# A change to a kernel

A Trainium2 kernel in Tile for eight cores. Each change is traced through the code before it is run; then its result is given, and at the end why.

## The inputs

From the reference program:

~~~python
kernel_name = 'mk_rec_standalone_d1_rec_r8_585824'
_drawn_inputs = setup_float32
def setup_float32(seed: int=0):
    np.random.seed(seed)
    _w = jnp.asarray
    def _rec_inputs():
        import jax
        import jax.numpy as jnp
        _rk = jax.random.key(0)
        r_x = -0.000154596 + 0.999967 * jax.random.normal(jax.random.fold_in(_rk, 1), (2048, 64, 128), jnp.float32)
        return r_x
    r_x = _rec_inputs()
    def _L0_rec_setup():
        import jax, jax.numpy as jnp
        import numpy as np
        B, F, E = (2048, 64, 128)
        ATT_D, HEADS = (32, 4)
        def _split_heads(t):
            b, f, _ = t.shape
            return t.reshape(b, f, HEADS, ATT_D).transpose(2, 0, 1, 3)
        key = jax.random.key(0)
        k0, k1, k2, k3, k4 = jax.random.split(key, 5)
        return {'x': jax.random.normal(k0, (B, F, E), dtype=jnp.float32), 'W_query': jax.random.normal(k1, (E, ATT_D * HEADS), dtype=jnp.float32) * 0.05, 'W_key': jax.random.normal(k2, (E, ATT_D * HEADS), dtype=jnp.float32) * 0.05, 'W_value': jax.random.normal(k3, (E, ATT_D * HEADS), dtype=jnp.float32) * 0.05, 'W_res': jax.random.normal(k4, (E, ATT_D * HEADS), dtype=jnp.float32) * 0.05}
    _L0_rec_all = _L0_rec_setup()
    _L0_rec_in = {k: v for k, v in _L0_rec_all.items() if k in ('W_query', 'W_key', 'W_value', 'W_res')}
    del _L0_rec_all
    return {'r_x': r_x, 'L0_rec_W_query': _L0_rec_in['W_query'], 'L0_rec_W_key': _L0_rec_in['W_key'], 'L0_rec_W_value': _L0_rec_in['W_value'], 'L0_rec_W_res': _L0_rec_in['W_res']}
def setup_float32(seed=0):
    import zlib
    import numpy as np
    out = dict(_drawn_inputs(seed))
    spreads = {}
    factors = {}
    for name, (base, spread) in spreads.items():
        noise = np.random.default_rng([zlib.crc32(name.encode()), seed]).standard_normal(out[name].shape)
        drawn = base * np.exp(spread * noise) if base else spread * noise
        out[name] = jnp.asarray(drawn.astype(out[name].dtype))
    for name, factor in factors.items():
        out[name] = (out[name] * factor).astype(out[name].dtype)
    return out
def setup_inputs():
    return {k: jnp.asarray(v).astype(jnp.bfloat16) for k, v in setup_float32(0).items()}
~~~

## The kernel

This version passes the check below.

~~~python
from concourse import bass, mybir
from concourse.libnrt import ArmIdentity
from concourse.kernels.custom_comms.operand import get_peer_info
from concourse.masks import make_identity
BF = mybir.dt.bfloat16
F32 = mybir.dt.float32
ACT = mybir.ActivationFunctionType
ALU = mybir.AluOpType
ENG = mybir.EngineType
NG = 16
NU = 2 * NG
CH = [[u] for u in range(NU)]
NC = len(CH)
CHUNK_OF = {u: c for c, us in enumerate(CH) for u in us}
S = 16
XPRE = 8
XLAG = 4
CRED = S // 2
XREM = 12
NF = 4
PAIR = 32
NCR = (NC - S) // CRED
CRED_AT = {12: (0, (1, 2, 3, 4)), 14: (0, (5, 6, 7)), 18: (1, (1, 2, 3, 4)), 20: (1, (5, 6, 7))}
_pa = {}
def peer(a, b):
    if not _pa:
        for k in range(128):
            arm = ArmIdentity(k, n=128)
            _pa[arm.logical] = arm.pa
    return get_peer_info(_pa[a], _pa[b])
def near_of(base):
    runs = [[], []]
    for r in range(1, 8):
        k = 0 if bin(peer(base + r, base).peer_dma_mask).count("1") == 16 else 1
        if runs[k] and runs[k][-1][1] == r:
            runs[k][-1][1] = r + 1
        else:
            runs[k].append([r, r + 1])
    return runs
def lanes(base, runs):
    return sum(bin(peer(base + r, base).peer_dma_mask).count("1") for a, b in runs for r in range(a, b))
def x_sender(base, g):
    near = [r for a, b in near_of(base)[0] for r in range(a, b)] or list(range(1, 8))
    return near[(g - XREM) % len(near)]
ORDER = """
W.4 T.0.0 W.1 TE.0.A T.1.1 Q.0.2 TEa.1.D K.0.3 TEb.1.D QE.0.A V.0.0 KE.0.A QM1.0 QYa.1.1 QYb.1.1 QM0.0 VE.0.A
T.2.2 S.0 QBa.1.A TE.2.D VB.0 QBb.1.A Ka.1.3 EX.0 Kb.1.3 V.1.0 KEa.1.D QXa.1.1 KEb.1.D QXb.1.1 K.2.2 QAa.1.D
VE.1.A AV.0 QAb.1.D KE.2.A Sa.1 VB.1 F0.0 Sb.1 EXa.1 R.0.3 F1a.0 Q.2.0 F1b.0 EXb.1 V.2.1 F2a.0 QE.2.A AVa.1
F2b.0 T.3.2 F3a.0 VE.2.A AVb.1 F3b.0 QM1.2 R.1.3 TE.3.A QM0.2 T.4.0 VB.2 F0.1 S.2 F1a.1 TE.4.A K.3.1 F1b.1
EX.2 Q.3.2 F2a.1 QY.4.0 F2b.1 F3a.1 QE.3.A F3b.1 AV.2 KE.3.A R.2.3 QM1.3 V.3.2 F0.2 QB.4.A QM0.3 K.4.1 F1a.2
VE.3.A S.3 F1b.2 KE.4.A T.5.0 F2a.2 VB.3 V.4.2 F2b.2 EX.3 QX.4.1 F3a.2 F3b.2 T.6.3 VE.4.D QA.4.A AV.3 TE.5.A
VB.4 R.3.2 F0.3 S.4 TE.6.A F1a.3 Q.5.1 F1b.3 EX.4 K.5.0 F2a.3 V.5.3 F2b.3 QE.5.A F3a.3 F3b.3 AV.4 KE.5.A R.4.2
QM1.5 Q.6.1 F0.4 VE.5.A QM0.5 K.6.0 F1a.4 QE.6.A S.5 VB.5 F1b.4 KE.6.A T.7.3 F2a.4 V.6.1 F2b.4 EX.5 R.5.0
F3a.4 F3b.4 T.8.2 QM1.6 QM0.6 TE.7.A AV.5 VE.6.D TE.8.A S.6 F0.5 Q.7.3 VB.6 F1a.5 EX.6 K.7.1 F1b.5 V.7.2 F2a.5
QE.7.A F2b.5 AV.6 F3a.5 KE.7.A F3b.5 R.6.0 QM1.7 Q.8.3 VE.7.A F0.6 QM0.7 K.8.1 F1a.6 QE.8.A S.7 VB.7 F1b.6
KE.8.A T.9.2 F2a.6 V.8.3 F2b.6 EX.7 R.7.1 F3a.6 F3b.6 T.10.0 QM1.8 QM0.8 TE.9.A AV.7 VE.8.D TE.10.A S.8 F0.7
Q.9.2 VB.8 F1a.7 EX.8 K.9.3 F1b.7 V.9.0 F2a.7 QE.9.A F2b.7 AV.8 F3a.7 KE.9.A F3b.7 R.8.1 QM1.9 VE.9.A Q.10.2
F0.8 QM0.9 K.10.3 F1a.8 QE.10.A S.9 VB.9 F1b.8 KE.10.A T.11.0 F2a.8 V.10.2 F2b.8 EX.9 R.9.3 F3a.8 F3b.8 T.12.1
QM1.10 QM0.10 TE.11.A AV.9 VE.10.D TE.12.A S.10 F0.9 Q.11.0 VB.10 F1a.9 EX.10 K.11.2 F1b.9 V.11.1 F2a.9
QE.11.A F2b.9 AV.10 F3a.9 KE.11.A F3b.9 Q.12.3 QM1.11 VE.11.A F0.10 R.10.0 QM0.11 K.12.2 F1a.10 QE.12.A S.11
VB.11 F1b.10 KE.12.A T.13.1 F2a.10 V.12.3 EX.11 F2b.10 R.11.2 F3a.10 F3b.10 T.14.0 QM1.12 QM0.12 TE.13.A AV.11
VE.12.D TE.14.A S.12 F0.11 Q.13.1 VB.12 EX.12 F1a.11 K.13.3 F1b.11 V.13.0 F2a.11 QE.13.A F2b.11 AV.12 F3a.11
KE.13.A F3b.11 R.12.2 QM1.13 VE.13.A Q.14.1 F0.12 QM0.13 K.14.3 F1.12 QE.14.A S.13 VB.13 KE.14.A T.15.0 F2.12
V.14.1 EX.13 R.13.3 QM1.14 T.16.2 F3.12 QM0.14 TE.15.A VE.14.D AV.13 TE.16.A S.14 F0.13 Q.15.0 VB.14 F1.13
EX.14 K.15.1 V.15.2 F2.13 QE.15.A AV.14 F3.13 KE.15.A R.14.3 QM1.15 Q.16.0 F0.14 VE.15.A QM0.15 K.16.1 F1.14
QE.16.A S.15 VB.15 KE.16.A T.17.2 F2.14 V.16.0 EX.15 R.15.1 QM1.16 T.18.3 F3.14 QM0.16 TE.17.A VE.16.D AV.15
TE.18.A S.16 F0.15 Q.17.2 VB.16 F1.15 EX.16 K.17.0 V.17.3 F2.15 QE.17.A AV.16 F3.15 KE.17.A R.16.1 QM1.17
Q.18.2 F0.16 VE.17.A QM0.17 K.18.0 F1.16 QE.18.A S.17 VB.17 KE.18.A T.19.3 F2.16 V.18.2 EX.17 R.17.0 QM1.18
T.20.1 F3.16 QM0.18 TE.19.A VE.18.D AV.17 TE.20.A S.18 F0.17 Q.19.3 VB.18 F1.17 EX.18 K.19.2 V.19.1 F2.17
QE.19.A AV.18 F3.17 KE.19.A R.18.0 QM1.19 Q.20.3 F0.18 VE.19.A QM0.19 K.20.2 F1.18 QE.20.A S.19 VB.19 KE.20.A
T.21.1 F2.18 V.20.3 EX.19 R.19.2 QM1.20 T.22.0 F3.18 QM0.20 TE.21.A VE.20.D AV.19 TE.22.A S.20 F0.19 Q.21.1
VB.20 F1.19 EX.20 K.21.3 V.21.0 F2.19 QE.21.A AV.20 F3.19 KE.21.A R.20.2 QM1.21 Q.22.1 F0.20 VE.21.A QM0.21
K.22.3 F1.20 QE.22.A S.21 VB.21 KE.22.A T.23.0 F2.20 V.22.1 EX.21 R.21.3 QM1.22 T.24.2 F3.20 QM0.22 TE.23.A
VE.22.D AV.21 TE.24.A S.22 F0.21 Q.23.0 VB.22 F1.21 EX.22 K.23.1 V.23.2 F2.21 QE.23.A AV.22 F3.21 KE.23.A
R.22.3 QM1.23 Q.24.0 F0.22 VE.23.A QM0.23 K.24.1 F1.22 QE.24.A S.23 VB.23 KE.24.A T.25.2 F2.22 V.24.0 EX.23
R.23.1 QM1.24 T.26.3 F3.22 QM0.24 TE.25.A VE.24.D AV.23 TE.26.A S.24 F0.23 Q.25.2 VB.24 F1.23 EX.24 K.25.0
V.25.3 F2.23 QE.25.A AV.24 F3.23 KE.25.A R.24.1 QM1.25 Q.26.2 F0.24 VE.25.A QM0.25 K.26.0 F1.24 QE.26.A S.25
VB.25 KE.26.A T.27.3 F2.24 V.26.2 EX.25 R.25.0 QM1.26 T.28.1 F3.24 QM0.26 TE.27.A VE.26.D AV.25 TE.28.A S.26
F0.25 Q.27.3 VB.26 F1.25 EX.26 K.27.2 V.27.1 F2.25 QE.27.A AV.26 F3.25 KE.27.A R.26.0 QM1.27 Q.28.3 F0.26
VE.27.A QM0.27 K.28.2 F1.26 QE.28.A S.27 VB.27 KE.28.A T.29.1 F2.26 V.28.3 EX.27 R.27.2 QM1.28 T.30.0 F3.26
QM0.28 TE.29.A VE.28.D AV.27 TE.30.A S.28 F0.27 Q.29.1 VB.28 F1.27 EX.28 K.29.3 V.29.0 F2.27 QE.29.A AV.28
F3.27 KE.29.A R.28.2 QM1.29 Q.30.1 F0.28 VE.29.A QM0.29 K.30.3 F1.28 QE.30.A S.29 VB.29 KE.30.A T.31.0 F2.28
V.30.1 EX.29 R.29.3 QM1.30 R.30.2 F3.28 QM0.30 TE.31.A VE.30.D AV.29 S.30 F0.29 Q.31.0 VB.30 F1.29 EX.30
K.31.1 F2.29 QE.31.A AV.30 F3.29 KE.31.A V.31.3 QM1.31 R.31.0 F0.30 VE.31.A QM0.31 F1.30 S.31 VB.31 F2.30
EX.31 F3.30 AV.31 F0.31 F1.31 F2.31 F3.31
""".split()
HALVED = {int(t.split(".")[1]) for t in ORDER if t.startswith("F3a")}
KEYS = [(c, hf, k) for c in range(NF) for hf in range(2) for k in range(2)]
KEYS += [(c, hf) for c in HALVED if c >= NF for hf in range(2)]
KEYS += [c for c in range(NF, S) if c not in HALVED]
def input_shard_spec():
    return {}
def kernel(tc, ins, outs):
    nc = tc.nc
    x, out = ins["r_x"], outs[0]
    ws = [ins["L0_rec_W_" + n] for n in ("query", "key", "value", "res")]
    xf = x.rearrange("(r g b) f e -> r g (b f) e", r=8, g=NG)
    of = out.rearrange("(r g b) f e -> r g (b f) e", r=8, g=NG)
    with (
        tc.sbuf_pool(name="recv", bufs=1) as rp,
        tc.sbuf_pool(name="const", bufs=1) as cp,
        tc.sbuf_pool(name="xin", bufs=XREM) as xp,
        tc.sbuf_pool(name="work", bufs=2) as wp,
        tc.psum_pool(name="mm", bufs=1) as mmp,
        tc.psum_pool(name="sp", bufs=1) as spp,
        tc.psum_pool(name="op", bufs=1) as opp,
    ):
        recv = rp.tile([128, 7, S, 512], BF, name="recv")
        w = cp.tile([128, 4, 128], BF, name="w")
        xs = [xp.tile([128, 8, 128], BF, name="xs") for _ in range(XREM)]
        xs += [rp.tile([128, 8, 128], BF, name=f"xr{g}") for g in range(XREM, NG)]
        def load(rank, g, sl=slice(0, 4), after=None):
            d = nc.sync.dma_start(xs[g][:].rearrange("p (m t) e -> p m (t e)", t=2)[:, sl],
                              xf[rank, g].rearrange("(m p two) e -> p m (two e)", m=4, two=2)[:, sl])
            if after is not None:
                tc.add_manual_dep(d.ins, after.ins.name, mybir.DependencyInfo(mybir.DependencyClass.Sync, mybir.DependencyReason.DATA),
                                  reason="pace the loads")
        for arm in tc.SwitchCoreId([ENG.SP], n=128):
            rank = arm.logical % 8
            load(rank, 0, slice(0, 2))
            load(rank, 0, slice(2, 4))
            for i in range(3):
                nc.sync.dma_start(w[:, i, :], ws[i][:, :])
            load(rank, 1)
            nc.sync.dma_start(w[:, 3, :], ws[3][:, :])
            load(rank, 2)
        for arm in tc.SwitchCoreId([ENG.SP], n=128):
            rank = arm.logical % 8
            for g in range(3, XREM if rank == 0 else XPRE):
                load(rank, g)
        zero = cp.tile([128, 512], BF, name="zero")
        nc.vector.memset(zero[:], 0.0)
        ident = cp.tile([128, 128], BF, name="ident")
        make_identity(nc, ident[:])
        mask = cp.tile([128, 2], F32, name="mask")
        nc.vector.memset(mask[:], 0.0)
        for h in range(4):
            nc.vector.memset(mask[32 * h : 32 * h + 32, h % 2 : h % 2 + 1], 1.0)
        wq2 = cp.tile([128, 2, 2, 2, 32], BF, name="wq2")
        nc.vector.memset(wq2[:], 0.0)
        for h2 in range(2):
            nc.vector.tensor_copy(wq2[:, h2, :, h2, :], w[:, 0, :].rearrange("p (a h d) -> p a h d", a=2, h=2)[:, :, h2, :])
        vbds = []
        for i in range(3):
            vb = cp.tile([128, 2, 16, 33], BF, name=f"vbd{i}")
            nc.gpsimd.memset(vb[:], 0.0)
            nc.gpsimd.memset(vb[0:64, 0, :, 32:33], 1.0)
            nc.gpsimd.memset(vb[64:128, 1, :, 32:33], 1.0)
            vbds.append(vb)
        r_all = cp.tile([128, NU, 2, 8], F32, name="r_all")
        okf = cp.tile([128, 8], F32, name="okf")
        nc.vector.memset(okf[:], 1.0)
        okv = cp.tile([128, 1], F32, name="okv")
        ones = cp.tile([128, 1], BF, name="ones")
        nc.vector.memset(ones[:], 1.0)
        xts, qs, ks, vs, es, os_, rps, sps, vps, ops, t1s, xps, pace, q0s, qps, kps = ({} for _ in range(16))
        def copy(eng, dst, src):
            (nc.vector.tensor_copy if eng == "D" else nc.scalar.copy)(dst, src)
        def own(table, key, make, hf):
            if hf != 1:
                table[key] = make()
            return table[key]
        def cols(hf, n):
            return slice(0, n) if hf is None else slice(hf * n // 2, (hf + 1) * n // 2)
        def T(i, slot=0, hf=None):
            xp_ = own(xps, i, lambda: mmp.tile([128, 4, 128], BF, name="xtp", tag=f"m{slot}"), hf)
            c = cols(hf, 128)
            for s in range(4):
                nc.tensor.transpose(xp_[:, s, c], xs[i // 2][c, 4 * (i % 2) + s, :], ident[c, c])
        def TE(i, eng="A", hf=None):
            xt = own(xts, i, lambda: wp.tile([128, 2, 128, 2], BF, name="xt", bufs=8), hf)
            c = cols(hf, 128)
            copy(eng, xt[:].rearrange("p m c t -> p m t c")[:, :, :, c], xps[i][:].rearrange("p (m t) c -> p m t c", t=2)[:, :, :, c])
        def project(table, key, name, slot, lhsT, i, hf):
            ps = own(table, key, lambda: mmp.tile([128, 512], F32, name=name, tag=f"m{slot}"), hf)
            c = cols(hf, 256)
            nc.tensor.matmul(ps[:].rearrange("p (m c) -> p m c", m=2)[:, :, c], lhsT,
                             xts[i][:].rearrange("p m c t -> p m (c t)")[:, :, c], start=True, stop=True)
        def part(ap, hf):
            return ap.rearrange("p (m c) -> p m c", m=2)[:, :, cols(hf, 256)]
        def Q(i, slot=1):
            project(qps, i, "psq", slot, w[:, 0, :], i, None)
        def QE(i, eng="A"):
            q0s[i] = wp.tile([128, 512], BF, name="q0", bufs=3)
            copy(eng, q0s[i][:], qps[i][:])
        def q_half(i, h2):
            if i not in qs or qs[i] is None:
                qs[i] = wp.tile([128, 2, 2, 4, 64], BF, name="q", bufs=4)
            return qs[i][:, h2].rearrange("p m c q -> p (m c q)")
        def QX(i, slot, hf=None, h2=0):
            project(qps, (i, h2), "psq", slot, wq2[:, h2].rearrange("p a h d -> p (a h d)"), i, hf)
        def QY(i, slot, hf=None):
            QX(i, slot, hf, 1)
        def QA(i, eng, hf=None, h2=0):
            copy(eng, part(q_half(i, h2), hf), part(qps[i, h2][:], hf))
        def QB(i, eng, hf=None):
            QA(i, eng, hf, 1)
        def QM0(i):
            nc.vector.tensor_scalar(q_half(i, 0), q0s[i][:], mask[:, 0:1], None, op0=ALU.mult)
        def QM1(i):
            nc.vector.tensor_scalar(q_half(i, 1), q0s[i][:], mask[:, 1:2], None, op0=ALU.mult)
        def K(i, slot=2, hf=None):
            project(kps, i, "psk", slot, w[:, 1, :], i, hf)
        def KE(i, eng="A", hf=None):
            k = own(ks, i, lambda: wp.tile([128, 2, 4, 64], BF, name="k", bufs=4), hf)
            copy(eng, part(k[:].rearrange("p m c q -> p (m c q)"), hf), part(kps[i][:], hf))
        def V(i, slot=0):
            vps[i] = mmp.tile([128, 512], F32, name="psv", tag=f"m{slot}")
            for c in range(4):
                for b in range(2):
                    nc.tensor.matmul(vps[i][64 * b : 64 * b + 64, c * 128 : (c + 1) * 128],
                                     xts[i][:, b, c * 32 : (c + 1) * 32, :].rearrange("p j t -> p (j t)"),
                                     w[:, 2, :], start=True, stop=True)
        def VE(i, eng="D"):
            vs[i] = wp.tile([128, 16, 32], BF, name="v", bufs=3)
            copy(eng, vs[i][:].rearrange("p a d -> p (a d)"), vps[i][:])
        def VB(i, j=None):
            vb = vbds[i % 3 if j is None else j]
            nc.gpsimd.tensor_copy(vb[0:64, 0, :, 0:32], vs[i][0:64])
            nc.gpsimd.tensor_copy(vb[64:128, 1, :, 0:32], vs[i][64:128])
        def VL(i):
            nc.gpsimd.tensor_copy(vbds[i % 3][0:64, 0, :, 0:32], vs[i][0:64])
        def VH(i, eng="D"):
            copy(eng, vbds[i % 3][64:128, 1, :, 0:32], vs[i][64:128])
        def S_(i, hf=None):
            sp_ = own(sps, i, lambda: spp.tile([128, 2, 512], F32, name="sp"), hf)
            q, k = qs[i], ks[i]
            for c in range(4)[cols(hf, 4)]:
                for b in range(2):
                    for hp in range(2):
                        rows = slice(64 * hp, 64 * hp + 64)
                        nc.tensor.matmul(
                            sp_[64 * b : 64 * b + 64, hp, c * 128 : c * 128 + 128],
                            k[rows, b, c, :],
                            q[rows, :, b, c, :].rearrange("p h (j t) -> p h t j", t=2),
                            start=True, stop=True)
        def EX(i, hf=None):
            e = own(es, i, lambda: wp.tile([128, 2, 4, 2, 2, 32], BF, name="e", bufs=3), hf)
            c = cols(hf, 512)
            nc.scalar.activation(e[:].rearrange("p a c h t j -> p a (c h t j)")[:, :, c], sps[i][:, :, c], ACT.Exp)
        def R(i, slot=3):
            rps[i] = mmp.tile([128, 2, 2, 128], F32, name="psr", tag=f"m{slot}")
            for b in range(2):
                for t in range(2):
                    nc.tensor.matmul(rps[i][:, t, b, :], xts[i][:, b, :, t], w[:, 3, :], start=True, stop=True)
        def AV(i, hf=None):
            op = own(ops, i, lambda: opp.tile([128, 2, 512], F32, name="op"), hf)
            opv = op[:, :, 0:264].rearrange("p t (b h d) -> p t b h d", b=2, h=4)
            e, vb = es[i], vbds[i % 3]
            for t in range(2):
                for h in range(4):
                    for c in range(4)[cols(hf, 4)]:
                        nc.tensor.matmul(
                            opv[32 * c : 32 * c + 32, t, :, h, :],
                            e[:, h // 2, c, h % 2, t, :],
                            vb[:, :, c * 4 + h, :],
                            start=True, stop=True, tile_position=(0, 32 * c))
        def o_of(i):
            return ops[i][:, :, 0:264].rearrange("p t (a d) -> p t a d", d=33)
        def F0(i):
            nc.vector.reciprocal(r_all[:, i], o_of(i)[:, :, :, 32])
        def F1(i, hf=None):
            t1 = own(t1s, i, lambda: wp.tile([128, 2, 8, 32], F32, name="t1"), hf)
            a = cols(hf, 8)
            shape = [128, 2, a.stop - a.start, 32]
            nc.vector.tensor_tensor(t1[:, :, a, :], o_of(i)[:, :, a, 0:32], r_all[:, i, :, a].unsqueeze(3).broadcast_to(shape), op=ALU.mult)
        def F2(i, hf=None):
            o = own(os_, i, lambda: wp.tile([128, 2, 2, 128], BF, name="o1", bufs=6), hf)
            b = cols(hf, 2)
            nc.vector.tensor_tensor(
                o[:, b].rearrange("p b t c -> p t b c"),
                t1s[i][:].rearrange("p t (b h) d -> p t b (h d)", b=2)[:, :, b],
                rps[i][:, :, b], op=ALU.add)
        def F3(i, hf=None):
            of_ = os_[i][:, cols(hf, 2)].rearrange("p m t c -> p (m t c)")
            pace[i] = nc.vector.tensor_scalar(of_, of_, 0.0, None, op0=ALU.max)
        def W(n):
            warm = opp.tile([128, 2, 512], F32, name="op")
            for _ in range(n):
                nc.tensor.matmul(warm[:, 0, :], zero[:, 0:128], zero[:], start=True, stop=True)
        def exact_unit(xst, u, dst_ap):
            xtp = mmp.tile([128, 4, 128], BF, name="xtp", tag="m0")
            for s in range(4):
                nc.tensor.transpose(xtp[:, s, :], xst[:, 4 * u + s, :], ident[:])
            xt = wp.tile([128, 2, 128, 2], BF, name="xt", bufs=8)
            nc.vector.tensor_copy(xt[:].rearrange("p m c t -> p m t c"), xtp[:].rearrange("p (m t) c -> p m t c", t=2))
            xts["x"] = xt
            qs["x"] = None
            Q("x")
            QE("x")
            QM0("x")
            QM1("x")
            K("x")
            KE("x")
            q, k, vb = qs["x"], ks["x"], vbds[u]
            ps = mmp.tile([128, 512], F32, name="psv", tag="m0")
            for c in range(4):
                for b in range(2):
                    nc.tensor.matmul(ps[64 * b : 64 * b + 64, c * 128 : (c + 1) * 128],
                                     xt[:, b, c * 32 : (c + 1) * 32, :].rearrange("p j t -> p (j t)"),
                                     w[:, 2, :], start=True, stop=True)
            v = wp.tile([128, 16, 32], BF, name="v", bufs=3)
            nc.vector.tensor_copy(v[:].rearrange("p a d -> p (a d)"), ps[:])
            nc.gpsimd.tensor_copy(vb[0:64, 0, :, 0:32], v[0:64])
            nc.gpsimd.tensor_copy(vb[64:128, 1, :, 0:32], v[64:128])
            sq = spp.tile([128, 2, 512], F32, name="sp")
            for c in range(4):
                for b in range(2):
                    for h2 in range(2):
                        for hp in range(2):
                            rows = slice(64 * hp, 64 * hp + 64)
                            c0 = c * 128 + h2 * 64
                            nc.tensor.matmul(sq[64 * b : 64 * b + 64, hp, c0 : c0 + 64], q[rows, h2, b, c, :], k[rows, b, c, :],
                                             start=True, stop=True)
            mx = wp.tile([128, 16], F32, name="mx", bufs=1)
            sqv = sq[:].rearrange("p a (n k) -> p (a n) k", k=64)
            nc.vector.tensor_reduce(mx[:], sqv, axis=mybir.AxisListType.X, op=ALU.max)
            sh = wp.tile([128, 16, 64], F32, name="sh", bufs=1)
            nc.vector.tensor_tensor(sh[:], sqv, mx[:].unsqueeze(2).broadcast_to([128, 16, 64]), op=ALU.subtract)
            pr = wp.tile([128, 16, 64], BF, name="pr", bufs=1)
            nc.scalar.activation(pr[:], sh[:], ACT.Exp)
            pt = spp.tile([128, 2, 512], F32, name="sp")
            for n in range(16):
                for b in range(2):
                    nc.tensor.matmul(pt[64 * b : 64 * b + 64, n // 8, (n % 8) * 64 : (n % 8) * 64 + 64], pr[:, n, :],
                                     ident[:, 64 * b : 64 * b + 64], start=True, stop=True)
            e = wp.tile([128, 2, 4, 2, 32, 2], BF, name="e", bufs=3)
            nc.scalar.copy(e[:].rearrange("p a c h j t -> p (a c h j t)"), pt[:].rearrange("p h c -> p (h c)"))
            R("x")
            op = opp.tile([128, 2, 512], F32, name="op")
            opv = op[:, :, 0:264].rearrange("p t (b h d) -> p t b h d", b=2, h=4)
            for t in range(2):
                for h in range(4):
                    for c in range(4):
                        nc.tensor.matmul(opv[32 * c : 32 * c + 32, t, :, h, :], e[:, h // 2, c, h % 2, :, t],
                                         vb[:, :, c * 4 + h, :], start=True, stop=True, tile_position=(0, 32 * c))
            op8 = op[:, :, 0:264].rearrange("p t (a d) -> p t a d", d=33)
            rz = wp.tile([128, 2, 8], F32, name="rz", bufs=1)
            nc.vector.reciprocal(rz[:], op8[:, :, :, 32])
            t1 = wp.tile([128, 2, 8, 32], F32, name="t1")
            nc.vector.tensor_tensor(t1[:], op8[:, :, :, 0:32], rz[:].unsqueeze(3).broadcast_to([128, 2, 8, 32]), op=ALU.mult)
            o = wp.tile([128, 2, 2, 128], BF, name="o1", bufs=6)
            nc.vector.tensor_tensor(o[:].rearrange("p b t c -> p t b c"),
                                    t1[:].rearrange("p t (b h) d -> p t b (h d)", b=2), rps["x"][:], op=ALU.add)
            of_ = o[:].rearrange("p m t c -> p (m t c)")
            nc.vector.tensor_scalar(of_, of_, 0.0, None, op0=ALU.max)
            nc.sync.dma_start(dst_ap[:, 2 * u : 2 * u + 2], o[:].rearrange("p m t c -> p m (t c)"))
        def credit(cc, credits, base, k, ranks):
            for r in ranks:
                p = peer(base, base + r)
                cc.remote_sem_update(credits[k], pid=p.peer_pid, routing_id=p.peer_routing_id,
                                     dma_engine_mask=p.peer_dma_mask & -p.peer_dma_mask,
                                     release=[recv[:, r - 1, CRED * k % S : CRED * k % S + CRED, :]])
        def store(a, b, ci, m0, m1, src):
            for m in range(m0, m1):
                nc.sync.dma_start(of[a:b, ci // 2].rearrange("r (m p two) e -> m p r (two e)", m=4, two=2)[m],
                                  src[:, :, 256 * (m - m0) : 256 * (m - m0) + 256])
        def send(cc, credits, ci, hf):
            o = os_[ci]
            f = cols(hf, 512)
            m = cols(hf, 2)
            m0 = 2 * (ci % 2)
            gx = (ci + 1) // 2 + XLAG
            last = hf != 0
            for arm in tc.SwitchCoreId([ENG.Pool, ENG.SP], n=128):
                rank = arm.logical % 8
                base = arm.logical - rank
                if rank == 0:
                    def own_store(m):
                        nc.sync.dma_start(
                            of[0, ci // 2].rearrange("(m p two) e -> p m (two e)", m=4, two=2)[:, m0 + m.start : m0 + m.stop],
                            o[:, m].rearrange("p m t c -> p m (t c)"))
                    if hf is None or ci == 0:
                        own_store(m)
                    elif hf == 1:
                        own_store(slice(0, 2))
                    near, far = near_of(base)
                    if ci < NF:
                        for k, runs in enumerate((near, far)):
                            if runs:
                                cc.wait_inc(sem_of[ci, hf, k], lanes(base, runs), acquire=[recv[:, a - 1 : b - 1, ci % S, f] for a, b in runs])
                            for a, b in runs:
                                store(a, b, ci, m0 + m.start, m0 + m.stop, recv[:, a - 1 : b - 1, ci % S, f])
                    elif hf is not None:
                        cc.wait_inc(sem_of[ci, hf], lanes(base, [[1, 8]]), acquire=[recv[:, :, ci % S, f]])
                        store(1, 8, ci, m0 + hf, m0 + hf + 1, recv[:, :, ci % S, f])
                    elif ci < PAIR or ci % 2:
                        n = 1 if ci < PAIR else 2
                        s0 = (ci - n + 1) % S
                        cc.wait_inc(sem_of[ci], n * lanes(base, [[1, 8]]), acquire=[recv[:, :, s0 : s0 + n, :]])
                        for j in range(n):
                            store(1, 8, ci, m0 - 2 * (n - 1 - j), m0 - 2 * (n - 1 - j) + 2, recv[:, :, s0 + j, :])
                    if last and ci % 2 == 1 and XREM <= gx - 1 < NG:
                        cc.wait_inc(xsems[gx - 1 - XREM], lanes(base, [[x_sender(base, gx - 1), x_sender(base, gx - 1) + 1]]),
                                    acquire=[xs[gx - 1][:]])
                    if last and ci in CRED_AT:
                        credit(cc, credits, base, *CRED_AT[ci])
                else:
                    p = peer(arm.logical, base)
                    if ci >= S and ci % CRED == 0 and hf != 1:
                        cc.wait_inc(credits[(ci - S) // CRED], 1, block_collective=True)
                    if last and ci % 2 == 0 and ci // 2 + XPRE < XREM:
                        load(rank, ci // 2 + XPRE, after=pace[ci])
                    if last and ci % 2 == 0 and XREM <= gx + 1 and gx < NG:
                        if gx >= XREM and rank == x_sender(base, gx):
                            cc.remote_dma(xs[gx][:].rearrange("p m e -> p (m e)"), xs[gx][:].rearrange("p m e -> p (m e)"),
                                          remote_sem=xsems[gx - XREM], pid=p.peer_pid, routing_id=p.peer_routing_id,
                                          dma_engine_mask=p.peer_dma_mask)
                        if gx >= XREM:
                            load(rank, gx, after=pace[ci])
                        if XREM <= gx + 1 < NG and rank == x_sender(base, gx + 1):
                            load(0, gx + 1, after=pace[ci])
                    is_far = int(bin(p.peer_dma_mask).count("1") != 16)
                    cc.remote_dma(recv[:, rank - 1, ci % S, f], o[:, m].rearrange("p m t c -> p (m t c)"),
                                  remote_sem=sem_of[ci, hf, is_far] if ci < NF else sem_of[ci] if hf is None else sem_of[ci, hf],
                                  pid=p.peer_pid, routing_id=p.peer_routing_id, dma_engine_mask=p.peer_dma_mask)
        with tc.collective(replica_groups=[list(range(8))], shared_outs=[recv[:], okf[:]] + [t[:] for t in xs[XREM:]],
                           sems=len(KEYS) + NCR) as cc:
            free = list(cc.sems)
            sem_of = {c: free.pop() for c in KEYS}
            for ci in range(S, NC):
                c = ci - S
                sem_of[ci] = sem_of[(c, 1, 1) if c < NF else (c, 1) if c in HALVED else c]
            credits = [free.pop() for _ in range(NCR)]
            oksem = sem_of[0, 0, 1]
            xsems = [sem_of[1, 0, 0], sem_of[2, 0, 0], sem_of[3, 0, 0], sem_of[4, 0]][: NG - XREM]
            with tc.manual_schedule(engines={ENG.PE, ENG.Activation, ENG.DVE, ENG.Pool}):
                fns = dict(VL=VL, VH=VH, QX=QX, QY=QY, T=T, TE=TE, Q=Q, QE=QE, QA=QA, QB=QB, QM0=QM0, QM1=QM1, K=K, KE=KE, V=V, VE=VE, VB=VB, S=S_, EX=EX,
                           R=R, AV=AV, F0=F0, F1=F1, F2=F2, F3=F3, W=W)
                for f in ("T", "TE", "QX", "QY", "QA", "QB", "K", "KE", "S", "EX", "AV", "F1", "F2", "F3"):
                    for hf in range(2):
                        fns[f + "ab"[hf]] = lambda *a, fn=fns[f], hf=hf: fn(*a, hf=hf)
                for step in ORDER:
                    f, i, *arg = step.split(".")
                    fns[f](int(i), *arg)
                    if f[:2] == "F3":
                        send(cc, credits, int(i), {"": None, "a": 0, "b": 1}[f[2:]])
                rf = r_all[:].rearrange("p u t a -> p (u t a)")
                lo = wp.tile([128, NU * 16], F32, name="lo", bufs=1)
                nc.vector.tensor_scalar(lo[:], rf, 1e-24, None, op0=ALU.is_gt)
                nc.vector.scalar_tensor_tensor(lo[:], rf, 1e24, lo[:], op0=ALU.is_lt, op1=ALU.mult)
                nc.vector.tensor_reduce(okv[:], lo[:], axis=mybir.AxisListType.X, op=ALU.min)
            for arm in tc.SwitchCoreId([ENG.Pool, ENG.SP], n=128):
                rank = arm.logical % 8
                base = arm.logical - rank
                if rank == 0:
                    tot = sum(bin(peer(base + r, base).peer_dma_mask).count("1") for r in range(1, 8))
                    cc.wait_inc(oksem, tot, acquire=[okf[:]])
                else:
                    p = peer(arm.logical, base)
                    cc.remote_dma(okf[:, rank : rank + 1], okv[:], remote_sem=oksem, pid=p.peer_pid,
                                  routing_id=p.peer_routing_id, dma_engine_mask=p.peer_dma_mask)
        okb = cp.tile([128, 1], BF, name="okb")
        okm = cp.tile([128, 1], F32, name="okm")
        nc.vector.tensor_reduce(okm[:], okf[:], axis=mybir.AxisListType.X, op=ALU.min)
        nc.vector.tensor_tensor(okb[:], okm[:], okv[:], op=ALU.mult)
        okp = mmp.tile([1, 1], F32, name="okp", tag="m1")
        nc.tensor.matmul(okp[:], okb[:], ones[:], start=True, stop=True)
        oki = cp.tile([1, 1], mybir.dt.int32, name="oki")
        nc.vector.tensor_copy(oki[:], okp[:])
        okr = nc.values_load(oki[0:1, 0:1], min_val=0, max_val=128)
        with tc.If(okr < 128):
            xg = x.rearrange("(g b) f e -> g (b f) e", b=16)
            og = out.rearrange("(g b) f e -> g (b f) e", b=16)
            with tc.For_i(0, 8 * NG, 1) as gi:
                xst = xp.tile([128, 8, 128], BF, name="xs")
                nc.sync.dma_start(xst[:].rearrange("p (m t) e -> p m (t e)", t=2),
                                  xg[bass.ds(gi, 1)].rearrange("o (m p two) e -> p (o m) (two e)", m=4, two=2))
                for u in range(2):
                    exact_unit(xst, u, og[bass.ds(gi, 1)].rearrange("o (m p two) e -> p (o m) (two e)", m=4, two=2))
~~~

## The check

Each version is built for the chip and then run in the instruction-level simulator with its race detector on. The run must end, and the outputs must be finite and agree with the reference within bounds. A version can fail by a data race, a semaphore race, a deadlock, NaN or inf, wrong values, a read of memory that it has not written, or a refusal by the build. The simulator fills memory that was never written with NaN and refuses most reads of bytes that still belong to an earlier tile. Tile gives a tile its slot at its first write; tiles of one tag take their slots in the order in which the code first writes them, while other ready work may be reordered; a deadlock over slots is found when the kernel is built.

## Change 1, to the kernel above

~~~diff
--- before.py
+++ after.py
@@ -16,7 +16,7 @@
 XPRE = 8
 XLAG = 4
 CRED = S // 2
-XREM = 12
+XREM = 11
 NF = 4
 PAIR = 32
 NCR = (NC - S) // CRED
@@ -399,8 +399,8 @@
                     p = peer(arm.logical, base)
                     if ci >= S and ci % CRED == 0 and hf != 1:
                         cc.wait_inc(credits[(ci - S) // CRED], 1, block_collective=True)
-                    if last and ci % 2 == 0 and ci // 2 + XPRE < XREM:
-                        load(rank, ci // 2 + XPRE, after=pace[ci])
+                    if last and ci % 2 == 0 and XPRE <= ci // 2 + XPRE - 3 < XREM:
+                        load(rank, ci // 2 + XPRE - 3, after=pace[ci])
                     if last and ci % 2 == 0 and XREM <= gx + 1 and gx < NG:
                         if gx >= XREM and rank == x_sender(base, gx):
                             cc.remote_dma(xs[gx][:].rearrange("p m e -> p (m e)"), xs[gx][:].rearrange("p m e -> p (m e)"),
@@ -415,7 +415,7 @@
                                   remote_sem=sem_of[ci, hf, is_far] if ci < NF else sem_of[ci] if hf is None else sem_of[ci, hf],
                                   pid=p.peer_pid, routing_id=p.peer_routing_id, dma_engine_mask=p.peer_dma_mask)
         with tc.collective(replica_groups=[list(range(8))], shared_outs=[recv[:], okf[:]] + [t[:] for t in xs[XREM:]],
-                           sems=len(KEYS) + NCR) as cc:
+                           sems=len(KEYS) + NCR + 1) as cc:
             free = list(cc.sems)
             sem_of = {c: free.pop() for c in KEYS}
             for ci in range(S, NC):
@@ -423,7 +423,7 @@
                 sem_of[ci] = sem_of[(c, 1, 1) if c < NF else (c, 1) if c in HALVED else c]
             credits = [free.pop() for _ in range(NCR)]
             oksem = sem_of[0, 0, 1]
-            xsems = [sem_of[1, 0, 0], sem_of[2, 0, 0], sem_of[3, 0, 0], sem_of[4, 0]][: NG - XREM]
+            xsems = [free.pop(), sem_of[1, 0, 0], sem_of[2, 0, 0], sem_of[3, 0, 0], sem_of[4, 0]][: NG - XREM]
             with tc.manual_schedule(engines={ENG.PE, ENG.Activation, ENG.DVE, ENG.Pool}):
                 fns = dict(VL=VL, VH=VH, QX=QX, QY=QY, T=T, TE=TE, Q=Q, QE=QE, QA=QA, QB=QB, QM0=QM0, QM1=QM1, K=K, KE=KE, V=V, VE=VE, VB=VB, S=S_, EX=EX,
                            R=R, AV=AV, F0=F0, F1=F1, F2=F2, F3=F3, W=W)
~~~

### Trace

1. The diff, hunk by hunk.
 - `XREM = 11`: pool `xin` has 11 buffers, `xs[11]` becomes an `rp` tile `xr11`, and `x_sender`, the rank 0 prologue and every `gx` test shift.
 - Paced loads: `g = ci//2 + 5`, kept when 8 <= g < 11.
 - `sems=len(KEYS) + NCR + 1`.
 - `xsems`: one freshly popped semaphore in front of the four reused ones, cut to `NG - XREM`.

2. Space and slots. A tile of [128, 8, 128] BF is 2048 bytes per partition. `xin` loses one and `recv` gains one, so the total does not move. Tag `xs` has 11 tiles for 11 buffers, first written in order 0 to 10 (0 to 2 in the first switch, then up to 10 in the rank 0 arm). The twelfth tile of the tag, `xst`, is written after the last transpose, so a slot is free. Closed.

3. Does every rank still load every group? Rank 0 loads 0 to 10 in the prologue. The others load 0 to 7. Then ci=6 gives g=8, ci=8 gives 9, ci=10 gives 10, ci=12 gives 11 and is refused, while ci=0, 2, 4 give 5, 6, 7 and are refused by `XPRE <=`. For ci even, gx = ci/2 + 4. At ci=14 gx=11 and `load(rank, gx, after=pace[ci])` covers g=11; ci=16, 18, 20, 22 cover 12 to 15. No group is missing or doubled.

4. Are the later loads still written before their readers? Group g is read by `T` of units 2g and 2g+1. `T.16` is written just before `F3.12`, and its load comes with `F3b.6`. `T.18` stands before `F3.14`, its load with `F3b.8`. `T.20` stands before `F3.16`, its load with `F3b.10`. `T.22` stands before `F3.18`, its load with `F3.14`. Each `pace` instruction is earlier in DVE order than the `F` steps that could depend on that transpose, so no cycle forms. `pace[ci]` exists for halved units, since `last` is true only at hf=1, after `F3b`.

5. The relay of g=11. At ci=12, gx=10, so `XREM <= gx + 1` holds. `gx >= XREM` fails, so nothing is sent, and the sender `near[0]` runs `load(0, 11, after=pace[12])`. At ci=14 it runs `remote_dma(xs[11] ...)` on `xsems[0]`, then `load(rank, 11)` overwrites its copy. Both touch the same tile, so Tile tracks the write after the read. On rank 0 the wait needs XREM <= gx-1, gx = (ci+1)/2 + 4: ci=15 gives gx=12 and waits on `xsems[0]`, acquiring `xs[11]`. `T.22` is written later. Last: ci=23 waits for g=15, before `T.30`. Closed by `acquire=[xs[gx - 1][:]]`.

6. Does the remote write hit bytes rank 0 is using? Rank 0's prologue stops at 10, so nothing local writes `xs[11]` there, and it has its own `rp` tile. It is in `shared_outs` through `xs[XREM:]`. No earlier reader exists.

7. Semaphore reuse. The g=11 send at ci=14 precedes the first credit wait at ci=16, so a reused semaphore would not be ordered against rank 0's first wait. Which one does it get? `free.pop()`, used nowhere else. Counts: 16 keys for c<4, 16 for c=4..11, 4 for c=12..15, NCR=2, plus 1: 39 pops of 39. `xsems[1]` to `[4]` are (1,0,0), (2,0,0), (3,0,0), (4,0), for g=12 to 15 at ci=16 to 22, the same g as before. The later `sem_of[ci]` take (c,1,1) and (c,1), so they do not overlap. Rank 0 sends credit 0 at ci=12 and 14, after its waits on units 1 to 4, and the senders wait on it at ci=16.

8. Can the earlier wait deadlock? Rank 0 stops at ci=15 for data sent at ci=14. That send needs no credit, and credit 0 left rank 0 by ci=14. The sender goes on regardless. Closed.

9. The sender choice. g=11 uses near[0], g=12 near[1], and so on; sender and waiter call the same function, and the count is `lanes` for that one rank. They agree.

10. One more semaphore: the Trainium skill's overview gives 256 per NeuronCore. The collective's own ceiling is not printed, so a refusal there is a residual doubt only.

11. Weighing. No fault was met. The riskiest new access is the uncredited remote write of `xs[11]` at ci=14, closed by the dedicated `free.pop()` semaphore and by rank 0 no longer loading that tile. The forecast is a pass.

Verdict before the run: it passes the check (chance of passing: 85 in 100).

### Result

The version passed the check.

## Why change 1 passed

A near version failed with a semaphore race:

~~~text
concourse.bass_interp.WorkerRaceCondition: Worker process crashed during simulation: 1 (exit code 1)
Worker 1 raised bass_rust.SemaphoreRace: core 1 (I-8169) increments semaphore 134:collective_33_88 from 48 to 64 and is ordered neither after SP (I-52717)'s wait for it >= 48 nor after core 3 (I-2562) (incremented it to 16), core 1 (I-2560) (incremented it to 32), core 2 (I-2561) (incremented it to 48), which that wait counted: on hardware it may land first and be what that wait saw instead.
~~~

From that version to this one:

~~~diff
--- before.py
+++ after.py
@@ -416,5 +416,5 @@
                                   pid=p.peer_pid, routing_id=p.peer_routing_id, dma_engine_mask=p.peer_dma_mask)
         with tc.collective(replica_groups=[list(range(8))], shared_outs=[recv[:], okf[:]] + [t[:] for t in xs[XREM:]],
-                           sems=len(KEYS) + NCR) as cc:
+                           sems=len(KEYS) + NCR + 1) as cc:
             free = list(cc.sems)
             sem_of = {c: free.pop() for c in KEYS}
@@ -424,5 +424,5 @@
             credits = [free.pop() for _ in range(NCR)]
             oksem = sem_of[0, 0, 1]
-            xsems = [sem_of[1, 0, 0], sem_of[2, 0, 0], sem_of[3, 0, 0], sem_of[4, 0], sem_of[5, 0]][: NG - XREM]
+            xsems = [free.pop(), sem_of[1, 0, 0], sem_of[2, 0, 0], sem_of[3, 0, 0], sem_of[4, 0]][: NG - XREM]
             with tc.manual_schedule(engines={ENG.PE, ENG.Activation, ENG.DVE, ENG.Pool}):
                 fns = dict(VL=VL, VH=VH, QX=QX, QY=QY, T=T, TE=TE, Q=Q, QE=QE, QA=QA, QB=QB, QM0=QM0, QM1=QM1, K=K, KE=KE, V=V, VE=VE, VB=VB, S=S_, EX=EX,
~~~

The riskiest place is the new g=11 relay. With `XREM = 11` its `remote_dma` into rank 0's `xs[11]` goes out at ci=14, before the first `block_collective=True` credit wait at ci=16. Nothing then orders the sender after rank 0's earlier wait on a reused semaphore, or after all the increments which that wait counted. `free.pop()` gives that transfer a slot of its own, and `sems=len(KEYS) + NCR + 1` supplies it: 39 slots, 39 pops. Its only count is the 16 from g=11, so only that transfer can meet the dependence that `acquire=[xs[gx - 1][:]]` sets up.

The near version put `sem_of[1, 0, 0]` first. In the message cores 3, 1 and 2 raise the semaphore to 48, SP waits for 48, and core 1 adds 16 more without being ordered after that wait or after the increments it counted. The message does not name the semaphore's key, but the code leaves one: three cores of 16 lanes each are the near ranks, the only near keys used again are `(1, 0, 0)`, `(2, 0, 0)` and `(3, 0, 0)`, and there they carry g=11, 12 and 13 from `near[0]`, `near[1]` and `near[2]`. Core 1 is `near[0]`, so this is unit 1's first-half near count followed by the g=11 relay.

In the earlier passing kernel the same entry served g=12, sent at ci=16 behind credit 0, whose `block_collective=True` wait runs on Pool and holds the sender's later transfers. That credit's `release=` covers `recv` slots 0 to 7, so it follows rank 0's stores of those units. The four reused entries keep that protection, still serving g=12 to 15. The deciding rule is the message's: an increment must be ordered after an earlier wait it could satisfy, or after the increments which that wait counted.

On a chip. No chip run of this version is shown, and a pass in the simulator leaves that open.

The trace in hindsight. The forecast was right. Step 7 decided it: the ci=14 send precedes the credit wait, and the popped semaphore has no other user. Its recount holds: 16 + 16 + 4 + 2 + 1 = 39. It lists only `(c,1,1)` and `(c,1)` for later units and omits plain keys 12 to 15, which units 28 to 31 take; these do not collide either.

Step 8 is false in "Rank 0 stops at ci=15": that `wait_inc` has no `block_collective`, so it holds no engine, and later uses of `xs[11]`, first `T.22`, wait. Its conclusion of no deadlock still stands. The pass settles step 10's doubt about the collective accepting one more semaphore in this build.

To carry over. When a remote transfer is moved ahead of a credit wait, check whether its semaphore was used earlier and whether the sender is still ordered after the receiver's wait on that use or after the increments which that wait counted; if it is ordered after neither, a slot with no other user removes the race.
